# A change to a kernel

A Trainium2 kernel in raw Bass. Each change is traced through the code before it is run; then its result is given, and at the end why.

## The inputs

From the reference program:

~~~python
kernel_name = 'mk_gnn_preln_d4_gnn_r16_e12ce8'
~~~

The reference program's inputs, by name, type and shape:

~~~text
x: float32 [3125, 48]
src: int32 [100000]
dst: int32 [100000]
edge_attr_40: float32 [100000, 40]
edge_weight: float32 [100000]
edge_weight1: float32 [100000, 1]
node_type_119: int32 [3125]
node_vec: float32 [3125]
L0_gnn_Wq: float32 [4, 48, 48]
L0_gnn_gq: float32 [4, 48]
L0_gnn_bq: float32 [4, 48]
L0_gnn_Wk: float32 [4, 48, 48]
L0_gnn_gk: float32 [4, 48]
L0_gnn_bk: float32 [4, 48]
L0_gnn_Wm: float32 [4, 48, 48]
L0_gnn_Wu: float32 [4, 96, 48]
L0_gnn_go: float32 [4, 48]
L0_gnn_bo: float32 [4, 48]
L0_gnn_F1W: float32 [40, 48]
L0_gnn_F1b: float32 [48]
L0_gnn_F2W: float32 [48, 48]
L0_gnn_F2b: float32 [48]
L0_gnn_gn: float32 [48]
L0_gnn_bn: float32 [48]
L0_gnn_emb: float32 [119, 32]
L0_gnn_adapt: float32 [32, 32]
L3_gnn_timestep: float32 [1]
L3_gnn_Wtm: float32 [128, 128]
L3_gnn_btm: float32 [128]
L3_gnn_W_in: float32 [48, 144]
L3_gnn_b_in: float32 [144]
L3_gnn_g_in: float32 [144]
L3_gnn_be_in: float32 [144]
L3_gnn_Wt1: float32 [128, 432]
L3_gnn_bt1: float32 [432]
L3_gnn_Wc1: float32 [144, 432]
L3_gnn_bc1: float32 [432]
L3_gnn_g1: float32 [432]
L3_gnn_be1: float32 [432]
L3_gnn_Wt2: float32 [128, 144]
L3_gnn_bt2: float32 [144]
L3_gnn_Wc2: float32 [432, 144]
L3_gnn_bc2: float32 [144]
L3_gnn_g2: float32 [144]
L3_gnn_be2: float32 [144]
L3_gnn_W_out: float32 [144, 48]
L3_gnn_b_out: float32 [48]
L3_gnn_g_out: float32 [48]
L3_gnn_be_out: float32 [48]
~~~

## The kernel

This version passes the check below. Parts that the changes do not touch are left out, as marked.

~~~python
import math
from contextlib import ExitStack, contextmanager
import numpy as np
import concourse.bass as bass
from concourse import mybir
from concourse.alu_op_type import AluOpType as ALU
ACT = mybir.ActivationFunctionType
F32 = mybir.dt.float32
BF16 = mybir.dt.bfloat16
F8 = mybir.dt.float8e4
I32 = mybir.dt.int32
I16 = mybir.dt.int16
U32 = mybir.dt.uint32
AX = mybir.AxisListType.X
P = 128
N, E, H, RBF, LAYERS, G = 3125, 100000, 48, 40, 4, 32
NB = -(-N // P)
NP = NB * P
# ... lines 19 to 25 left out
KT = NW + 1
# ... lines 27 to 39 left out
H1 = H + 1
GT = H1 + G
# ... lines 42 to 108 left out
def bucket(nc, c, ps, m, a, w, given, list1, list2, wins, ncold, feats, nodes, embp, z, adapt, mult, logm, table0,
# ... lines 110 to 153 left out
    tab0 = m.sb("bk_tab0", [P, NB, GT])
    tab0p = m.sb("bk_tab0p", [P, NB, 3, GT], BF16)
# ... lines 156 to 159 left out
    rest = match[:].rearrange("p r e -> p (r e)").bitcast(F32)[:, 0:NB * GT].rearrange("p (b f) -> p b f", f=GT)
# ... lines 161 to 167 left out
    with stage(nc, "bucket", *names, *[f"attr{k}" for k in range(4)], *[f"landed{k}" for k in range(RG)],
# ... lines 169 to 344 left out
        def _(act):
# ... lines 346 to 369 left out
            def named(q):
                bs = by_four[q]
                act.wait_ge(s_adapted, q + 1)
                act.copy(tab0[:, bs[0]:bs[-1] + 1, H1:GT],
# ... lines 374 to 571 left out
def spill_again(nc, c, ps, m, list1, wins, mask1, mask2, trips, ncold, spill_dst, spill_at, got, pos):
# ... lines 573 to 585 left out
    with stage(nc, "spill_again", "got", "iota", "step", "hot", "sums", "over", "colds") as (
            block, s_got, s_iota, s_step, s_hot, s_sums, s_over, s_colds):
        @block.sync
        def _(sp):
            sp.dma_start(got[:], list1[0:HOT, :].rearrange("(i p k) w -> p i k w", p=P, k=KT)[:, :, NW, R_CW:REC]
# ... lines 591 to 608 left out
        def _(dve):
# ... lines 610 to 615 left out
            link(dve.tensor_tensor(ge[:], bc(got[:, :, 3], KT), along(wins, NB), ALU.is_ge))
            link(dve.tensor_reduce(win[:], ge[:], AX, ALU.add))
            link(dve.tensor_scalar(valid[:], got[:, :, 3], 0.0, None, ALU.is_ge))
            dve.tensor_tensor(hot[:], ge[:, :, 0:NW], ge[:, :, 1:KT], ALU.subtract).then_inc(s_hot, 1)
            link(dve.tensor_copy(spill_at, got[:, :, 2:4]))
            link(dve.tensor_scalar(place[:], got[:, :, 3], 0.0, None, ALU.max))
# ... lines 622 to 665 left out
def node_rows(nc, c, ps, a, layer, h, logm, vec, wqk, wm, wmT, wub, wu, queryp, table, queries, acc, nmax, near, ahead, m):
# ... lines 667 to 681 left out
    both = m.sb("nr_both", [P, NB, W])
# ... lines 683 to 697 left out
    with stage(nc, "node_rows", "w", "vec", "wu", "link", "centred", "scaled", "cols", "turned", "hT", "qk", "got", "sq", "var",
               "std", "both", "rest", "parts", "upper", "wm", "wmT", "wmu", "wu2", "out", "near", "ahead",
               *[f"table{i}" for i in range(NC)]) as (
# ... lines 701 to 703 left out
        def _(sp):
# ... lines 705 to 715 left out
            def write(i):
# ... lines 717 to 720 left out
                for bs, to in homes(s):
                    sp.dma_start(rows(table, bs), to.rearrange("p b i f -> p b (i f)")).then_inc(s_table[i], 16)
                sp.dma_start(rows(queries, s), queryp[:, s].rearrange("p b i f -> p b (i f)")).then_inc(s_out, 16)
            def windows(i):
                for j in range(i + 1):
                    sp.wait_ge(s_table[j], 16 * len(homes(CS[j])))
                for k in FINE_OF[i]:
                    sp.dma_start(near[:, k].rearrange("p i f -> p (i f)"), table[WIN[k]:WIN[k] + P, :]).then_inc(s_near, 16)
# ... lines 729 to 743 left out
        def _(pool):
# ... lines 745 to 748 left out
            pool.memset(acc, 0.0)
# ... lines 750 to 786 left out
        def _(act):
# ... lines 788 to 791 left out
            def got(i):
# ... lines 793 to 812 left out
            for i in range(NC + 2):
                if i < NC:
# ... lines 815 to 818 left out
                    got(i)
# ... lines 820 to 865 left out
                if i:
                    norm(i - 1)
                    parts(i - 1)
def gate_edges(nc, c, ps, m, list1, lists, table0, spill_dst, starts, embp, acc, w1, dead, second, choice):
    list2, spilt, place2, w2 = second
    sel, off, tops, base, wbase = choice
    EARLY, BACK = 12, 8
    TAKE = [range(0, 6), range(6, 12), range(12, 18), range(18, 23), range(23, 28), range(28, 33), range(33, 38)]
    Q = len(TAKE)
    U = Q * NB
    CHUNK = [(0, 8), (8, 20), (20, 32), (32, KT)]
    MAKE = [(side, a, b if side == "s" else min(b, NW)) for a, b in CHUNK for side in ("d", "s")]
    NM = len(MAKE)
    MAKE_AT = [range(NM * q // Q, NM * (q + 1) // Q) for q in range(Q)]
    TURN = [(n, side, range(k, min(k + 4, b))) for n, (side, a, b) in enumerate(MAKE) for k in range(a, b, 4)]
# ... lines 881 to 887 stand in the diff
    W4 = P // 4
    loc, byte = m.sb("gt_loc", [P, 2, KT], I32), m.sb("gt_byte", [P, 2, KT], I32)
    quarter, word = m.sb("gt_quarter", [P, 2, 2, KT], BF16), m.sb("gt_word", [P, 2, 2, KT], I32)
    count = m.sb("gt_count", [P, W4], BF16)
    same = m.sb("gt_same", [P, 2, 12, W4], BF16)
    hot_s, hot_d = m.sb("gt_hot_s", [P, HB, KT, P], F8), m.sb("gt_hot_d", [P, HB, NW, P], F8)
    hotT_s, hotT_d = m.sb("gt_hotT_s", [P, 2, KT, P], F8), m.sb("gt_hotT_d", [P, 2, NW, P], F8)
    emb = m.sb("gt_emb", [P, 2, 6, G])
    prod = m.sb("gt_prod", [P, 2, 6, G])
    dots = m.sb("gt_dots", [P, 2, 6])
    gate = m.sb("gt_gate", [P, 2, 6, H1])
    msg = m.sb("gt_msg", [P, 4, 6, 3, H1])
    names = ["near", "at", "hot", "turned", "copied", "rows", "emb", "prod", "msg", "rest", "split2", "sum", "added",
             "link", "second", "back", "same", "dots", "gate"]
    with stage(nc, "gate", *names, *[f"rec{k}" for k in range(HB)], *[f"outh{k}" for k in range(HB)], "outt0", "outt1",
               "outa0", "outa1", "outa2", *[f"far{k}" for k in range(4)]) as (
            block, s_near, s_at, s_hot, s_turned, s_copied, s_rows, s_emb, s_prod, s_msg, s_rest, s_split2, s_sum,
            s_added, s_link, s_second, s_back, s_same, s_dots, s_gate, *dmas):
        s_rec, s_outh, s_outt, s_outa, s_far = dmas[0:3], dmas[3:6], dmas[6:8], dmas[8:11], dmas[11:15]
        @block.sync
        def _(sp):
            def load(i):
                if i >= HB:
                    sp.wait_ge(s_msg, Q * (i - HB + 1))
                    sp.wait_ge(s_emb, Q * (i - HB + 1))
                    sp.wait_ge(s_at, 4 * (i - HB + 1))
                    sp.wait_ge(s_outa[i % HB], 16 * (i // HB))
                sp.dma_start(rec[:, i % HB].rearrange("p k w -> p (k w)"),
                             list1[P * KT * i:P * KT * (i + 1), :].rearrange("(p k) w -> p (k w)", k=KT)
                             ).then_inc(s_rec[i % HB], 16)
# ... lines 918 to 922 left out
            for i in range(NB):
                flat = lambda v, n: v[:, n].rearrange("p k e -> p (k e)")
                sp.wait_ge(s_rec[i % HB], 16 * (i // HB + 1))
                sp.dma_start(lists["attr"][i].rearrange("p (k f) -> p k f", f=RBF), rec[:, i % HB, :, 0:RBF]
                             ).then_inc(s_outa[i % HB], 16)
                sp.wait_ge(s_hot, NM * (i + 1))
                sp.dma_start(lists["hot_s"][i], flat(hot_s, i % HB)).then_inc(s_outh[i % HB], 16)
                sp.dma_start(lists["hot_d"][i], flat(hot_d, i % HB)).then_inc(s_outh[i % HB], 16)
# ... lines 931 to 933 left out
                if i + HB < NB:
                    load(i + HB)
# ... lines 936 to 938 left out
            for n in range(HB):
                times = (NB - 1 - n) // HB + 1
# ... lines 941 to 946 left out
        def _(pool):
# ... lines 948 to 952 left out
            def remainders(u):
                n, x = len(TAKE[u % Q]), msg[:, u % 4]
                pool.wait_ge(s_msg, u + 1)
                pool.tensor_tensor(x[:, 0:n, 1, :], x[:, 0:n, 0, :], high(x[:, 0:n, 0, :]), ALU.subtract).then_inc(s_rest, 1)
                pool.wait_ge(s_rest, u + 1)
                pool.tensor_tensor(x[:, 0:n, 2, :], x[:, 0:n, 1, :], high(x[:, 0:n, 1, :]), ALU.subtract).then_inc(s_split2, 1)
            def gates(u):
                i, q = divmod(u, Q)
                n, a, b = len(TAKE[q]), TAKE[q][0], TAKE[q][-1] + 1
                pool.wait_ge(s_dots, u + 1)
                pool.tensor_tensor(gate[:, u % 2, 0:n, 0:H], rec[:, i % HB, a:b, R_GATE:R_GATE + H],
                                   bc(dots[:, u % 2, 0:n], H), ALU.add).then_inc(s_gate, 1)
            def store(i):
                pool.indirect_dma_start(list2, bass.IndirectOffsetOnAxis(place2[:, i:i + 1], 0), spilt[:, i, 1:],
                                        None).then_inc(s_second, 16)
            fetch(0)
            pool.iota(base[:], [[P, 32]], base=0, channel_multiplier=0, allow_small_or_imprecise_dtypes=True)
# ... lines 970 to 978 stand in the diff
                    fetch(u // Q + 1)
            remainders(U - 1)
        @block.tensor
        def _(pe):
            def turn_hot(i, x):
                n, side, ks = TURN[x]
                y = NT * i + x
                pe.wait_ge(s_hot, NM * i + n + 1)
                if y >= 2:
                    pe.wait_ge(s_copied, y - 1)
                hot = hot_s if side == "s" else hot_d
                for j, k in enumerate(ks):
                    ins = pe.matmul(ps[:, y % 2, P * j:P * j + P], hot[:, i % HB, k, :], c["identb"][:], start=True, stop=True)
                ins.then_inc(s_turned, 1)
            def rows(i, q, turns):
                u = Q * i + q
                turns = list(turns)
# ... lines 996 to 1003 stand in the diff
                        turn_hot(*turns.pop(0))
                    if k == NW:
                        pe.wait_ge(s_far[i % 4], 16 * (i // 4 + 1))
# ... lines 1007 to 1013 stand in the diff
                ins.then_inc(s_rows, 1)
# ... lines 1015 to 1024 stand in the diff
                for x in TURN_OF[q]:
                    turn_hot(0, x)
            pe.wait_ge(s_near, 16 * NW)
            for u in range(U + 3):
                i, q = divmod(u, Q)
                turns = []
                if q and i + 1 < NB:
                    turns = [(i + 1, x) for x in TURN_OF[q - 1]]
                elif not q and 0 < i < NB:
                    for x in TURN_OF[Q - 1]:
                        turn_hot(i, x)
                if u < U:
                    rows(i, q, turns)
                if u >= 3:
                    total(*divmod(u - 3, Q))
        @block.scalar
        def _(act):
# ... lines 1042 to 1051 left out
            def emb_in(u):
# ... lines 1053 to 1056 left out
                for j, k in enumerate(TAKE[q]):
                    ins = act.mul(emb[:, u % 2, j, :], ps[:, 4 + u % 2, G * j:G * j + G], rec[:, i % HB, k, R_CW:R_CW + 1])
# ... lines 1059 to 1062 left out
            for u in range(U):
# ... lines 1064 to 1072 left out
        def _(dve):
            link = Link(dve, s_link)
            def at_nodes(i):
                at = i % 2
                dve.wait_ge(s_rec[i % HB], 16 * (i // HB + 1))
                if i >= 2:
                    dve.wait_ge(s_hot, NM * (i - 1))
                dve.tensor_scalar(loc[:, 0, :], rec[:, i % HB, :, R_SRC], -float(P * i), None, ALU.add).then_inc(s_at, 1)
                dve.tensor_tensor(loc[:, 1, :], rec[:, i % HB, :, R_DST], starts, ALU.subtract).then_inc(s_at, 1)
                dve.tensor_scalar(dead[:, i, :], rec[:, i % HB, :, R_SRC], 0.0, -BIG, ALU.is_lt, ALU.mult).then_inc(s_at, 1)
                dve.wait_ge(s_at, 4 * i + 3)
                dve.tensor_tensor(w1[:, i, :], rec[:, i % HB, :, R_W1], dead[:, i, :], ALU.add).then_inc(s_at, 1)
# ... lines 1085 to 1090 left out
                    side, a, b = MAKE[n]
                    m, v = NM * i + n, "sd".index(side)
                    if m >= 2:
                        dve.wait_ge(s_hot, m - 1)
                    dve.tensor_tensor(same[:, m % 2, 0:b - a, :], along(count[:], b - a),
                                      bc(quarter[:, i % 2, v, a:b], W4), ALU.is_equal).then_inc(s_same, 1)
            def one_hots(i, ns):
                for n in ns:
                    side, a, b = MAKE[n]
                    m, v = NM * i + n, "sd".index(side)
                    if n == 0 and i >= HB:
                        dve.wait_ge(s_outh[i % HB], 32 * (i // HB))
                        dve.wait_ge(s_sum, Q * (i - HB + 1))
                    dve.wait_ge(s_same, m + 1)
                    to = (hot_s if side == "s" else hot_d)[:, i % HB, a:b, :].bitcast(I32)
                    dve.tensor_tensor(to, same[:, m % 2, 0:b - a, :], bc(word[:, i % 2, v, a:b].bitcast(F32), W4), ALU.mult
# ... lines 1107 to 1113 stand in the diff
                dve.wait_ge(s_prod, u + 1)
# ... lines 1115 to 1121 stand in the diff
                dve.tensor_tensor(msg[:, u % 4, 0:n, 0, :], got[:, :, 0:H1], gate[:, u % 2, 0:n, :], ALU.mult
# ... lines 1123 to 1129 stand in the diff
            link(dve.tensor_copy(sel[:], bc(tops[0:3 * KT], P)))
            link(dve.tensor_scalar(off[:], c["ident"][:], 1.0, BIG, ALU.subtract, ALU.mult))
            link(dve.memset(wbase[:], 2.0 ** 20))
            link(dve.tensor_copy(wbase[:, 0:KT], starts))
            link(dve.memset(acc[:], 0.0))
            link(dve.memset(gate[:], 1.0))
            link(dve.tensor_copy(count[:], c["iota"][:, 0:W4]))
            at_nodes(0)
            dve.wait_ge(s_at, 4)
            for n in range(0, NM, 2):
                same_quarter(0, range(n, n + 2))
# ... lines 1141 to 1148 stand in the diff
                            at_nodes(i + 1)
# ... lines 1150 to 1158 stand in the diff
    ready, cold_list, cold_mask, queries = cold
    COLD_AT = 4, 6, 8
    TAKE = [range(0, 10), range(10, 20), range(20, 29), range(29, KT)]
    Q = len(TAKE)
    U = Q * NB
    RG = [range(k, min(k + 4, KT)) for k in range(0, KT, 4)]
    NR = len(RG)
    R_AT = [(8, NR), (0, 3), (3, 6), (6, 8)]
    LAG = 2 * Q + 2
    TOPS = [NR * i + R_AT[q][1] for i in range(NB) for q in (1, 2, 3, 0)]
    VB = 4
    far = m.sb("at_far", [P, 4, 3, KH], BF16)
    attr = m.sb("at_attr", [P, 2, KT, RBF])
    hot_s = m.sb("at_hot_s", [P, 2, KT, P], F8)
    key = m.sb("at_key", [P, 2, 10, H1])
# ... lines 1174 to 1188 left out
    with stage(nc, "attend", *names, *rings) as (
            block, s_keys, s_rowk, s_key, s_dot, s_score, s_split, s_turned, s_rows, s_laid, s_top, s_max, s_mgot, s_shift,
            s_prob, s_h, s_val, s_rest, s_split2, s_sum, s_added, s_link, s_minus, s_others, s_cold, s_coldi, s_coldr, *dmas):
        s_attr, s_hots, s_hotT, s_far = dmas[0:2], dmas[2:4], dmas[4:4 + HT], dmas[4 + HT:8 + HT]
        @block.sync
        def _(sp):
# ... lines 1195 to 1211 left out
            def last(i, h):
                if h == 0 and i >= 2:
                    sp.wait_ge(s_sum, Q * (i - 1))
                sp.dma_start(*half(hot_s[:, i % 2], lists["hot_s"][i], P, h)).then_inc(s_hots[i % 2], 16)
            def in_step(u, h):
                v = u - LAG - 3 + h
                if h == 0 and u < U:
# ... lines 1219 to 1235 left out
        def _(pool):
            def fetch(i):
                if i >= 4:
                    pool.wait_ge(s_h, Q * (i - 3))
                pool.indirect_dma_start(far[:, i % 4].rearrange("p i f -> p (i f)"), None, table,
                                        bass.IndirectOffsetOnAxis(spill_dst[:, i:i + 1], 0)).then_inc(s_far[i % 4], 16)
            def fetch_cold():
                idx = ready["idx"]
                pool.wait_ge(s_coldi, 2)
                pool.indirect_dma_start(ready["got"][:].rearrange("p n f -> p (n f)"), None, table,
# ... lines 1246 to 1264 left out
            for u in range(U + LAG + 2):
                i, q = divmod(u, Q)
                if 0 <= u - LAG - 2 < U:
                    remainders(u - LAG - 2)
                if u < U:
# ... lines 1270 to 1276 left out
        def _(pe):
# ... lines 1278 to 1281 left out
            def keys(i, q):
# ... lines 1283 to 1289 left out
                for j, k in enumerate(TAKE[q]):
                    if k == NW:
                        pe.wait_ge(s_far[i % 4], 16 * (i // 4 + 1))
                    for n in range(3):
                        where, what = place(i, k, n, 0)
                        pe.matmul(ps[:, 0, H1 * j:H1 * j + H1], where, what, start=(n == 0), stop=(n == 2))
# ... lines 1296 to 1322 left out
            def values(i, q):
# ... lines 1324 to 1326 left out
                for j, k in enumerate(TAKE[q]):
                    for n in range(3):
                        where, what = place(i, k, n, H1)
                        ins = pe.matmul(ps[:, 5, H1 * j:H1 * j + H1], where, what, start=(n == 0), stop=(n == 2))
                ins.then_inc(s_h, 1)
            def total(i, q):
                v = Q * i + q
                pe.wait_ge(s_split2, v + 1)
                if q == 0:
                    pe.wait_ge(s_hots[i % 2], 32 * (i // 2 + 1))
                    if i:
                        pe.wait_ge(s_added, i)
                for j, k in enumerate(TAKE[q]):
                    ins = pe.matmul(ps[:, 6, 0:3 * H1], hot_s[:, i % 2, k, :], high(val[:, v % VB, j].rearrange("p n f -> p (n f)")),
                                    start=(k == 0), stop=(k == KT - 1))
                ins.then_inc(s_sum, 1)
            for u in range(U + LAG + 3):
# ... lines 1344 to 1354 left out
                if 0 <= u - LAG < U:
# ... lines 1356 to 1363 left out
        def _(act):
# ... lines 1365 to 1400 left out
            for u in range(U + LAG + 2):
# ... lines 1402 to 1404 left out
                if 0 <= u - LAG - 1 < U:
                    weigh(*divmod(u - LAG - 1, Q))
                if u < U:
# ... lines 1408 to 1414 left out
        def _(dve):
# ... lines 1416 to 1469 left out
            def add(i):
                dve.wait_ge(s_sum, Q * (i + 1))
                dve.tensor_reduce(acc[:, i, :], ps[:, 6, 0:3 * H1].rearrange("p (n f) -> p f n", f=H1), AX, ALU.add
                                  ).then_inc(s_added, 1)
            dve.memset(minus_big[:], -BIG).then_inc(s_minus, 1)
            for u in range(U + LAG + 4):
# ... lines 1476 to 1478 left out
                if 1 <= u <= U:
# ... lines 1480 to 1494 left out
def cold_gate(nc, c, ps, m, list1, table0, embs, mask, trips, base, acc, w2, starts, lists, w1_2):
# ... lines 1496 to 1504 left out
    got, emb = m.sb("cg_got", [P, 3, GT], BF16), m.sb("cg_emb", [P, 3, G], BF16)
    row, erow = m.sb("cg_row", [P, GT]), m.sb("cg_erow", [P, G])
    prod, dot = m.sb("cg_prod", [P, G]), m.sb("cg_dot", [P, 1])
    msg, hot = m.sb("cg_msg", [P, H1]), m.sb("cg_hot", [P, P])
    with stage(nc, "cold_gate", "rec", "idx", "rows", "step", "hot", "sum", "passed", "made2", "turned2",
# ... lines 1510 to 1523 left out
        def _(pool):
            with pool.Fori(0, trips_of(pool, trips, 0)) as i:
                pool.wait_ge(s_idx, i + 1)
                pool.sem_inc(s_passed, 1)
                pool.indirect_dma_start(got[:].rearrange("p n f -> p (n f)"), None, table0,
# ... lines 1529 to 1550 left out
        def _(dve):
# ... lines 1552 to 1557 left out
            with dve.Fori(0, trips_of(dve, trips, 0)) as i:
# ... lines 1559 to 1571 left out
                link(dve.tensor_tensor(row[:], got[:, 0, :], got[:, 1, :], ALU.add))
                link(dve.tensor_tensor(row[:], row[:], got[:, 2, :], ALU.add))
                link(dve.tensor_tensor(erow[:], emb[:, 0, :], emb[:, 1, :], ALU.add))
                link(dve.tensor_tensor(erow[:], erow[:], emb[:, 2, :], ALU.add))
                link(dve.tensor_tensor(prod[:], row[:, H1:GT], erow[:], ALU.mult))
# ... lines 1577 to 1583 left out
                a = acc[:, bass.ds(b, 1), :].rearrange("p o f -> p (o f)")
                dve.tensor_tensor(a, a, ps[:, 0, 0:H1], ALU.add).then_inc(s_step, 1)
def cold_rows(m, width):
    return {"rec": m.sb("cold_rec", [P, width]), "none": m.sb("cold_none", [P, 1]), "idx": m.sb("cold_idx", [P, 2], U32),
            "got": m.sb("cold_got", [P, 3, KH], BF16), "other": m.sb("cold_other", [P, 3, H1], BF16)}
def cold_update(nc, c, ps, m, ready, rows, table, dots, mask, trips, base, acc, nmax, h, tmp, recip, vec, wu):
    bits, PER, FREE = 5, 16, 4
    rec, none, idx, got, other = (ready[k] for k in ("rec", "none", "idx", "got", "other"))
# ... lines 1592 to 1600 left out
    both = m.sb("nu_both", [P, NB, K])
    xT = m.sb("nu_xT", [K, NP])
    mean, var = m.sb("nu_mean", [P, NB]), m.sb("nu_var", [P, NB])
    with stage(nc, "cold_update", "rec", "idx", "rows", "step", "out", "laid", "max", "prob", "turned", "copied", "sum", "acc", "passed", "ready",
               "link", "gap", "kept", "msg", "flipped", "xT", "up", "leak", "left", "mid", "sq", "var", "std") as (
            block, s_rec, s_idx, s_rows, s_step, s_out, s_laid, s_max, s_prob, s_turned, s_copied, s_sum, s_acc, s_passed, s_ready,
            s_link, s_gap, s_kept, s_msg, s_flipped, s_xT, s_up, s_leak, s_left, s_mid, s_sq, s_var, s_std):
# ... lines 1608 to 1615 left out
        def _(pool):
            pool.memset(both[:, :, H:64], 0.0).then_inc(s_gap, 1)
            with pool.Fori(0, trips_of(pool, trips, 0)) as i:
                pool.wait_ge(s_idx, i + 1)
                pool.sem_inc(s_passed, 1)
                pool.indirect_dma_start(got[:].rearrange("p n f -> p (n f)"), None, table,
# ... lines 1622 to 1627 left out
        def _(pe):
# ... lines 1629 to 1635 left out
            def turned(g):
# ... lines 1637 to 1639 left out
                pe.wait_ge(s_msg, chunk + 1)
# ... lines 1641 to 1695 left out
        def _(dve):
            dve.sem_inc(s_ready, 1)
            with dve.Fori(0, trips_of(dve, trips, 0)) as i:
# ... lines 1699 to 1703 left out
                link(dve.tensor_tensor(row[:], got[:, 0, :], got[:, 1, :], ALU.add))
                link(dve.tensor_tensor(row[:], row[:], got[:, 2, :], ALU.add))
# ... lines 1706 to 1731 left out
                a = acc[:, bass.ds(b, 1), :].rearrange("p o f -> p (o f)")
# ... lines 1733 to 1758 left out
            link(dve.tensor_scalar(recip, acc[:, 0:NB, H], 1e-10, None, ALU.max))
            link(dve.reciprocal(recip, recip))
            for s in CS:
                dve.tensor_tensor(both[:, s, 64:K], acc[:, s, 0:H], bc(recip[:, s], H), ALU.mult).then_inc(s_msg, 1)
# ... lines 1763 to 1769 left out
def sum_rows(m, name, width):
    return {"rec": m.sb(f"{name}_rec", [P, width]), "none": m.sb(f"{name}_none", [P, 1]), "idx": m.sb(f"{name}_idx", [P, 1], U32),
            "got": m.sb(f"{name}_got", [P, 3, H1], BF16)}
class ColdSums:
    SEMS = ("rec", "idx", "rows", "step", "out", "laid", "max", "prob", "turned", "copied", "sum", "acc", "passed", "ready")
    PER, FREE, BITS = 11, 4, 6
    def __init__(self, c, ps, m, name, ready, rows, words, mask, trips, n_trips, base, acc, nmax, table, bank):
        self.c, self.ps, self.rows, self.words, self.mask, self.trips, self.n_trips = c, ps, rows, words, mask, trips, n_trips
        self.base, self.acc, self.nmax, self.table, self.bank = base, acc, nmax, table, bank
        self.rec, self.none, self.idx, self.got = (ready[k] for k in ("rec", "none", "idx", "got"))
# ... lines 1780 to 1794 left out
    def fetch(self, pool):
        with pool.Fori(0, self.count(pool)) as i:
            pool.wait_ge(self.s_idx, i + 1)
            pool.sem_inc(self.s_passed, 1)
            pool.indirect_dma_start(self.got[:].rearrange("p n f -> p (n f)"), None, self.table,
# ... lines 1800 to 1803 left out
        c, ps, k = self.c, self.ps, self.bank
# ... lines 1805 to 1816 left out
    def softmax(self, dve):
        c, ps, k, rec, none, got, row, out_of = self.c, self.ps, self.bank, self.rec, self.none, self.got, self.row, self.out_of
        w_from, w_to, w_score = self.words
        dve.sem_inc(self.s_ready, 1)
        with dve.Fori(0, self.count(dve)) as i:
# ... lines 1822 to 1826 left out
            link(dve.tensor_tensor(row[:], got[:, 0, :], got[:, 1, :], ALU.add))
            link(dve.tensor_tensor(row[:], row[:], got[:, 2, :], ALU.add))
# ... lines 1829 to 1849 left out
            a = self.acc[:, bass.ds(b, 1), :].rearrange("p o f -> p (o f)")
# ... lines 1851 to 1853 left out
def sum_edges(nc, c, ps, m, cold, acc, x, h, tmp, recip):
# ... lines 1855 to 1862 left out
    with stage(nc, "sum_edges", "wide", "done", "moved", "step", "low", "exp", *[f"{k}_{i}" for i in range(2) for k in ColdSums.SEMS]
# ... lines 1864 to 1878 left out
        def _(pe):
# ... lines 1880 to 1883 left out
            for g, bs in enumerate(groups):
                for j, b in enumerate(bs):
                    ks = touch(b)
                    for k in ks:
                        w, at = WEND[k] - WIN[k], P - (WIN[k] - P * b)
                        ins = pe.matmul(ps[:, 6 + g, H1 * j:H1 * j + H1], wide[0:w, at:at + P], acc[0:w, k, :], start=(k == ks[0]),
# ... lines 1890 to 1898 left out
        def _(dve):
# ... lines 1900 to 1904 left out
            link(dve.tensor_scalar(recip[:, rest], acc[:, FINE:NW, H], 1e-30, None, ALU.max))
# ... lines 1906 to 1909 left out
            dve.tensor_tensor(h[:, rest, :], acc[:, FINE:NW, 0:H], bc(recip[:, rest], H), ALU.mult)
# ... lines 1911 to 1917 left out
def weigh_edges(nc, c, ps, m, lists, table, w1, w1_2, sel, off, nmax, prob, spill_src, far, hotT_next, hot_next,
# ... lines 1919 to 1921 left out
    J = NB + 1
# ... lines 1923 to 1935 left out
    with stage(nc, "weigh", "split", "turned", "rows", "laid", "top", "max", "got", "shift", "prob", "link",
               "clear", "far", "next", "table", *[f"in{k}" for k in range(R)]) as (
# ... lines 1938 to 1955 left out
        def _(pool):
            pool.wait_ge(s_table, 16)
            for k in range(NW):
                pool.indirect_dma_start(far[:, k].rearrange("p n f -> p (n f)"), None, table,
# ... lines 1960 to 1996 left out
        def _(act):
            act.dma_start(table.rearrange("(b p) w -> p b w", p=P), hp[:].rearrange("p b i f -> p b (i f)")).then_inc(s_table, 16)
# ... lines 1999 to 2043 left out
def gather_sums(nc, c, ps, m, lists, far, hotT, hot, hp, prob, acc, table, cold):
    TAKE = [range(0, 10), range(10, 20), range(20, 29), range(29, NW)]
    Q = len(TAKE)
    J = NB + 1
    U = Q * J
    PB = 10
    VB = (0, 1, 6, 7)
    SL, SV, LAG = hot.shape[1], 6, 4
# ... lines 2052 to 2055 left out
    with stage(nc, "sums1", "zero", "h", "val0", "val1", "rest", "split2", "sum", "out", "crec", "cstep", "cidx", "crows", *[f"src{k}" for k in range(SL)],
# ... lines 2057 to 2075 left out
        def _(pool):
            for v in range(U):
                n, x = len(TAKE[v % Q]), val[:, v % SV]
                if v == CROWS:
                    pool.wait_ge(s_cidx, 2)
                    for one, _, _, _ in cold:
                        pool.indirect_dma_start(one["got"][:].rearrange("p n f -> p (n f)"), None, table,
# ... lines 2083 to 2087 left out
        def _(pe):
            def values(j, q):
# ... lines 2090 to 2094 left out
                for x, k in enumerate(TAKE[q]):
                    for n in range(3):
                        where, what = ((hotT[:, j % SL, k, :], hp[:, j, n, :]) if j < NB else (c["identb"][:], far[:, k, n, :]))
                        ins = pe.matmul(ps[:, VB[v % 4], H1 * x:H1 * x + H1], where, what, start=(n == 0), stop=(n == 2))
# ... lines 2099 to 2113 left out
            for u in range(U + LAG):
                if u < U:
# ... lines 2116 to 2119 left out
        def _(act):
            for v in range(1, U, 2):
# ... lines 2122 to 2129 left out
        def _(dve):
# ... lines 2131 to 2152 left out
            for v in range(U + 2):
                if v == CIDX:
                    cold_tiles()
                if v < U and v % 2 == 0:
# ... lines 2157 to 2159 left out
            dve.wait_ge(s_sum, U)
            for g in range(-(-NW // PB)):
                n = min(PB, NW - PB * g)
                dve.tensor_copy(acc[:, PB * g:PB * g + n, :],
# ... lines 2164 to 2173 left out
def rows_of_edges(sp, lists, ring, s_in, s_used):
    for x in range(NP3 * NB):
# ... lines 2176 to 2178 left out
        sp.dma_start(ring[:, x % 4, 0:P * (b - a)], lists["hot_s"][i][:, P * a:P * b]).then_inc(s_in[x % 4], 16)
# ... lines 2180 to 2189 left out
def count_edges(nc, c, m, ps, lists, spill_at, C, spare, top):
    ACT_BANKS = 4
    DVE_BANKS = len(BANKS) - ACT_BANKS
    SL, HELD = 3, 23
# ... lines 2194 to 2205 left out
    with stage(nc, "count", "iota", "none", "made", "spilt", "used", "copied", "copied_v", *[f"in{k}" for k in range(SL)]) as (
            block, s_iota, s_none, s_made, s_spilt, s_used, s_copied, s_copied_v, *s_in):
        @block.sync
        def _(sp):
            for i in range(NB):
                if AFTER[i] is not None:
                    sp.wait_ge(s_used, NW * (AFTER[i] + 1))
                for side, name in enumerate(("hot_s", "hot_d")):
# ... lines 2214 to 2407 left out
def first_nodes(nc, m, a, h, tmp, acc, recip, vec, wu):
    mean, var = m.sb("fn_mean", [P, NB]), m.sb("fn_var", [P, NB])
    with stage(nc, "first_nodes", "step", "rows", "var", "std", "gap") as (block, step, s_rows, s_var, s_std, s_gap):
# ... lines 2411 to 2423 left out
        def _(dve):
            link = Link(dve, step)
            link(dve.tensor_scalar(recip[:], acc[:, 0:NB, H], 1e-8, None, ALU.max))
            link(dve.reciprocal(recip[:], recip[:]))
            link(dve.tensor_tensor(tmp[:], acc[:, 0:NB, 0:H], bc(recip[:], H), ALU.mult))
# ... lines 2429 to 2441 left out
def first_part(nc, c, m, ps, a, x, h, tmp, table0, embs, embp, mult, logm, list1, lists, spill_dst, starts, mask, trips, base, w1,
               dead, sel, off, second, w1_2, choice):
    table = nc.dram_tensor("table", [NP, 3 * KH], BF16).ap()
    queries = nc.dram_tensor("queries", [NP, 3 * H1], BF16).ap()
    rows_of = lambda t: t.rearrange("(b p) w -> p b w", p=P)
    acc = m.sb("acc", [P, 32, H1])
# ... lines 2448 to 2450 left out
    with ExitStack() as ctx0:
        gate_edges(nc, c, ps, Memory(nc, ctx0), list1, lists, table0, spill_dst, starts, embp, acc, w1, dead, second, choice)
    with ExitStack() as ctx0:
        cold_gate(nc, c, ps, Memory(nc, ctx0), list1, table0, embs, mask, trips, base, acc, second[3], starts, lists, w1_2)
# ... lines 2455 to 2459 left out
    with ExitStack() as ctx0:
        first_nodes(nc, Memory(nc, ctx0), a, h, tmp, acc, recip, vec, wu)
    with nc.Fori(0, LAYERS) as layer:
        with ExitStack() as ctx0:
            ready = cold_rows(Memory(nc, ctx0), REC)
            with ExitStack() as ctx2:
# ... lines 2466 to 2470 left out
                with ExitStack() as ctx3:
                    node_rows(nc, c, ps, a, layer, h, logm[:], vec, wqk, wm, wmT, wub, wu, queryp, table, queries, acc[:], nmax[:],
                              near, first, Memory(nc, ctx3))
                attend(nc, c, ps, t, lists, table, near, hotT_s, hotT_d, queryp, dead, sel, acc, nmax, spill_dst,
                       (ready, list1[COLD:COLD + P, :], mask, queries))
            with ExitStack() as ctx2:
                cold_update(nc, c, ps, Memory(nc, ctx2), ready, list1[COLD:COLD + CAP + P, :], table, queries, mask, trips, base, acc,
                            nmax, h, tmp, recip[:], vec, wu)
def second_part(nc, c, ctx, ps, x, h, tmp, lists, list1, list2, w1, w1_2, w2, sel, off, wbase, mask, mask2, trips):
    m = Memory(nc, ctx)
    table = nc.dram_tensor("table1", [NP, 3 * H1], BF16).ap()
    acc, nmax = m.sb("acc1", [P, 64, H1]), m.sb("nmax1", [P, 64])
# ... lines 2483 to 2487 left out
    with ExitStack() as ctx0:
# ... lines 2489 to 2493 left out
        with stage(nc, "rows1", "step", "var", "std", "clear", "one") as (block, step, s_var, s_std, s_clear, s_one):
            @block.gpsimd
            def _(pool):
                pool.memset(tab[:, :, H:H1], 1.0).then_inc(s_one, 1)
                pool.memset(acc[:], 0.0).then_inc(s_clear, 1)
# ... lines 2499 to 2522 left out
    with ExitStack() as ctx0:
# ... lines 2524 to 2526 left out
        with ExitStack() as ctx1:
            weigh_edges(nc, c, ps, Memory(nc, ctx1), lists, table, w1, w1_2, sel, off, nmax, prob[:], spill_src[:], far, hotT, hot,
                        hp)
        with ExitStack() as ctx1:
            gather_sums(nc, c, ps, Memory(nc, ctx1), lists, far, hotT, hot, hp, prob, acc, table,
                        [(ready[0], list1[COLD:COLD + P, :], (R_SRC, R_W1), mask), (ready[1], list2[COLD2:COLD2 + P, :], (1, 0), mask2)])
    with ExitStack() as ctx0:
        t = Memory(nc, ctx0)
        cold = [ColdSums(c, ps, t, "cs1", ready[0], list1[COLD:COLD + CAP + P, :], (R_SRC, R_DST, R_W1), mask, trips, 1, wbase, acc,
                         nmax, table, 0),
                ColdSums(c, ps, t, "cs2", ready[1], list2[COLD2:COLD2 + CAP2 + P, :], (1, 2, 0), mask2, trips, 3, wbase, acc, nmax,
                         table, 3)]
        sum_edges(nc, c, ps, t, cold, acc, x[:], h[:], tmp[:], recip[:])
def needed(eng, many):
    return eng.If(eng.value_load(many[0:1, 0:1], min_val=0, max_val=1) > 0)
class Left:
    RING = 5
# ... lines 2544 to 2555 left out
    def products(self, pe, out, rows, *sems, C=None):
        landed, s_pieces, s_added = sems[0:self.RING], *sems[self.RING:]
        pe.sem_inc(s_pieces, self.RING)
        pe.sem_inc(s_added, 1)
        with pe.Fori(0, NB) as d:
            pe.wait_ge(s_added, d + 1)
# ... lines 2562 to 2569 left out
def degrees(nc, c, m, ps, C, dinv, many, again, left, top, x, h, tmp, start):
# ... lines 2571 to 2610 left out
    with ExitStack() as ctx, stage(nc, "deg_left", *Left.SEMS) as (block, *sems):
        s_added = sems[-1]
# ... lines 2613 to 2622 left out
        def _(dve):
            with needed(dve, many):
                with dve.Fori(0, NB) as d:
                    dve.wait_ge(sems[Left.RING], d * NB + (NB + Left.RING))
                    o = dinv[:, bass.ds(d, 1)]
                    dve.tensor_scalar(o, ps[:, 5, 0:1], 1.0, None, ALU.add).then_inc(s_added, 1)
# ... lines 2629 to 2639 left out
    def __init__(self, c, ps, m, name, y, sq, rows, loads, relu_before=False, relu_after=False, eps=1e-5):
        self.c, self.ps, self.y, self.sq, self.rows, self.loads = c, ps, y, sq, rows, loads
# ... lines 2642 to 2686 left out
class Spread:
# ... lines 2688 to 2691 left out
        self.nc, self.c, self.ps, self.C, self.dinv, self.many, self.left = nc, c, ps, C, dinv, many, left
# ... lines 2693 to 2699 left out
    def run(self, name, g, out, start, norm, more):
        nc, ps, C, parts, scaled, dinv = self.nc, self.ps, self.C, self.parts, self.scaled, self.dinv
# ... lines 2702 to 2705 left out
        with stage(nc, name, "scaled", "p0", "rest", "p1", "split", "summed", "added", "step", "more", "extra", *Norm.SEMS,
                   *Left.SEMS) as (
                block, s_scaled, s_p0, s_rest, s_p1, s_split, s_summed, s_added, s_step, s_more, s_extra, *sems):
# ... lines 2709 to 2724 left out
            def _(dve):
# ... lines 2726 to 2757 left out
                for n, bs in enumerate(ENDS):
                    for d in bs:
                        dve.wait_ge(s_summed, d + 1)
                        dve.tensor_reduce(out[:, d, :], ps[:, d % AHEAD, 0:3 * H].rearrange("p (k f) -> p f k", f=H), AX, ALU.add
                                          ).then_inc(s_added, 1)
                    dve.wait_ge(s_added, bs[-1] + 1)
# ... lines 2764 to 2778 left out
            def _(pe):
# ... lines 2780 to 2791 left out
                for d in range(AHEAD, NB):
                    if norm is not None and d in norm.SUM_AT:
                        norm.total(pe, norm.SUM_AT.index(d))
                    pe.wait_ge(s_added, d - AHEAD + 1)
# ... lines 2796 to 2808 left out
def steps(nc, m, ps, C, dinv, many, left, h, spare, start, count):
# ... lines 2810 to 2818 left out
    with stage(nc, "steps", "scaled", "rest", "upper", "last", "summed", "added", "step", "more",
               *[f"{k}_{t}" for t in range(count) for k in Left.SEMS]) as (
            block, s_scaled, s_rest, s_upper, s_last, s_summed, s_added, s_step, s_more, *sems):
# ... lines 2822 to 2834 left out
        def _(dve):
# ... lines 2836 to 2857 left out
            def end(t, n):
                bs = GROUPS[n]
                for d in bs:
                    y = NB * t + d
                    dve.wait_ge(s_summed, y + 1)
                    dve.tensor_reduce(h[:, d, :], ps[:, y % AHEAD, 0:3 * H].rearrange("p (k f) -> p f k", f=H), AX, ALU.add
                                      ).then_inc(s_added, 1)
                dve.wait_ge(s_added, NB * t + bs[-1] + 1)
# ... lines 2866 to 2880 left out
        def _(pe):
# ... lines 2882 to 2889 left out
            for t in range(count):
                for d in range(AHEAD):
                    if t:
                        pe.wait_ge(s_added, NB * t + d - AHEAD + 1)
# ... lines 2894 to 2907 left out
                for d in range(AHEAD, NB):
                    pe.wait_ge(s_added, NB * t + d - AHEAD + 1)
# ... lines 2910 to 2922 left out
def batch_norm(nc, c, ps, name, y, sq, gain, bias, before, relu_before=False, relu_after=False, eps=1e-5):
# ... lines 2924 to 2970 left out
def wide_layer(nc, c, m, ps, y, memory, z, wide, spare, eps=1e-5):
    PER, J = 2, C9 // MC
# ... lines 2973 to 2982 left out
    with stage(nc, "wide_layer", "w0", "w1", "turned", "copied", "mixed", "relu", "step", "mean", "squared", "var", "root", "fold",
               "summed", "added", "rows", "taken", "ones") as (
            block, s_w0, s_w1, s_turned, s_copied, s_mixed, s_relu, s_step, s_mean, s_squared, s_var, s_root, s_fold, s_summed,
            s_added, s_rows, s_taken, s_ones):
        s_w = (s_w0, s_w1)
        @block.sync
        def _(sp):
            for j in range(1, J):
                if j >= 2:
                    sp.wait_ge(s_added, S_ * (j - 1))
# ... lines 2993 to 2995 left out
        def _(pe):
# ... lines 2997 to 3016 left out
            def sum_up(j):
# ... lines 3018 to 3021 left out
                for q, bs in enumerate(sums):
                    x = S_ * j + q
                    if x >= 2:
                        pe.wait_ge(s_added, x - 1)
# ... lines 3026 to 3040 left out
        def _(act):
# ... lines 3042 to 3072 left out
            for j in range(J):
# ... lines 3074 to 3078 left out
                if j:
                    act.wait_ge(s_added, S_ * j)
# ... lines 3081 to 3085 left out
        def _(dve):
            link = Link(dve, s_step)
            dve.memset(ones, 1.0).then_inc(s_ones, 1)
            for j in range(J):
# ... lines 3090 to 3104 left out
                for q, bs in enumerate(sums):
# ... lines 3106 to 3108 left out
                    if j == 0:
                        dve.tensor_copy(o, p).then_inc(s_added, 1)
                    else:
                        dve.tensor_tensor(o if j + 1 < J else y[:, bs[0]:bs[-1] + 1, :], o, p, ALU.add).then_inc(s_added, 1)
# ... lines 3113 to 3207 left out
def last_nodes(nc, m, ps, a, te, x, h, tmp, kept, w_in):
# ... lines 3209 to 3220 left out
    with stage(nc, "last_nodes", "step", "angles", "weights", "w_in", "added", "kept", "var", "std", "turn", "sin", "mixed", "relu", "rows",
               "time", "te") as (block, step, s_angles, s_weights, s_w_in, s_added, s_kept, s_var, s_std, s_turn, s_sin, s_mixed,
                                 s_relu, s_rows, s_time, s_te):
        @block.sync
        def _(sp):
# ... lines 3226 to 3230 left out
            sp.wait_ge(s_added, 1)
# ... lines 3232 to 3252 left out
        def _(dve):
            link = Link(dve, step)
            dve.tensor_tensor(x[:], x[:], h[:], ALU.add).then_inc(s_added, 1)
            dve.wait_ge(s_added, 1)
# ... lines 3257 to 3284 left out
def network(nc, m, ps, a, o):
# ... lines 3286 to 3288 left out
    lists = {"hot_s": nc.dram_tensor("rows_src", [NB, P, KT * P], F8).ap(),
             "hotT_s": nc.dram_tensor("rows_src_t", [NB, P, KT * P], F8).ap(),
             "hot_d": nc.dram_tensor("rows_dst", [NB + 1, P, NW * P], F8).ap(),
             "hotT_d": nc.dram_tensor("rows_dst_t", [NB + 1, P, NW * P], F8).ap(),
             "attr": nc.dram_tensor("attr", [NB, P, KT * RBF], F32).ap()}
    table0 = nc.dram_tensor("table0", [NP, 3 * GT], BF16).ap()
# ... lines 3295 to 3398 left out
        network(nc, Memory(nc, ctx), ctx.enter_context(nc.psum_tensor("banks", [P, 8, 512], F32)), a, o)
# ... lines 3400 to 3402 left out
~~~

## The check

Each version is built for the chip and then run in the instruction-level simulator with its race detector on. The run must end, and the outputs must be finite and agree with the reference within bounds. A version can fail by a data race, a semaphore race, a deadlock, NaN or inf, wrong values, a read of memory that it has not written, or a refusal by the build. The simulator fills memory that was never written with NaN and refuses most reads of bytes that still belong to an earlier tile.

## Change 1, to the kernel above

~~~diff
--- before.py
+++ after.py
@@ -881,7 +881,7 @@
     NT = len(TURN)
     TURN_OF = [[x for x, (n, _, _) in enumerate(TURN) if n in MAKE_AT[q]] for q in range(Q)]
     NEEDS = [1 + max(x for x, (_, _, ks) in enumerate(TURN) if any(k in ks for k in take)) for take in TAKE]
-    HB = 3
+    HB, GOT = 3, (2, 3, 7)
     near = m.sb("gt_near", [P, NW, 3, GT], BF16)
     far = m.sb("gt_far", [P, 4, 3, GT], BF16)
     rec = m.sb("gt_rec", [P, HB, KT, REC])
@@ -970,9 +970,9 @@
             for i in range(EARLY):
                 store(i)
             for u in range(U):
+                gates(u)
                 if u:
                     remainders(u - 1)
-                gates(u)
                 if EARLY + u < NB:
                     store(EARLY + u)
                 if u % Q == 0 and u // Q + 1 < NB:
@@ -996,8 +996,9 @@
                 if turns:
                     turn_hot(*turns.pop(0))
                 pe.wait_ge(s_copied, NT * i + NEEDS[q])
+                if u >= 3:
+                    pe.wait_ge(s_msg, u - 2)
                 if u >= 2:
-                    pe.wait_ge(s_msg, u - 1)
                     pe.wait_ge(s_emb, u - 1)
                 for j, k in enumerate(TAKE[q]):
                     if j and j % 2 == 0 and turns:
@@ -1007,7 +1008,7 @@
                     for n in range(3):
                         where, table = ((hotT_d[:, i % 2, k, :], near[:, k, n, :]) if k < NW else
                                         (c["identb"][:], far[:, i % 4, n, :]))
-                        pe.matmul(ps[:, 2 + u % 2, GT * j:GT * j + GT], where, table, start=(n == 0), stop=(n == 2))
+                        pe.matmul(ps[:, GOT[u % 3], GT * j:GT * j + GT], where, table, start=(n == 0), stop=(n == 2))
                     for n in range(3):
                         ins = pe.matmul(ps[:, 4 + u % 2, G * j:G * j + G], hotT_s[:, i % 2, k, :],
                                         embp[:, i, G * n:G * n + G], start=(n == 0), stop=(n == 2))
@@ -1015,10 +1016,10 @@
             def total(i, q):
                 u = Q * i + q
                 pe.wait_ge(s_split2, u + 1)
-                if q == 0 and i >= 2:
-                    pe.wait_ge(s_added, i - 1)
+                if q == 0 and i:
+                    pe.wait_ge(s_added, i)
                 for j, k in enumerate(TAKE[q]):
-                    ins = pe.matmul(ps[:, 6 + i % 2, 0:3 * H1], hot_s[:, i % HB, k, :],
+                    ins = pe.matmul(ps[:, 6, 3 * H1 * (i % 2):3 * H1 * (i % 2) + 3 * H1], hot_s[:, i % HB, k, :],
                                     high(msg[:, u % 4, j].rearrange("p n f -> p (n f)")), start=(k == 0), stop=(k == KT - 1))
                 ins.then_inc(s_sum, 1)
             for q in range(Q):
@@ -1107,7 +1108,7 @@
                                       ).then_inc(s_hot, 1)
             def dot_products(u):
                 n = len(TAKE[u % Q])
-                got = ps[:, 2 + u % 2, 0:GT * n].rearrange("p (j f) -> p j f", f=GT)
+                got = ps[:, GOT[u % 3], 0:GT * n].rearrange("p (j f) -> p j f", f=GT)
                 dve.wait_ge(s_emb, u + 1)
                 dve.tensor_tensor(prod[:, u % 2, 0:n, :], got[:, :, H1:GT], emb[:, u % 2, 0:n, :], ALU.mult
                                   ).then_inc(s_prod, 1)
@@ -1115,7 +1116,7 @@
                 dve.tensor_reduce(dots[:, u % 2, 0:n], prod[:, u % 2, 0:n, :], AX, ALU.add).then_inc(s_dots, 1)
             def message(u):
                 n = len(TAKE[u % Q])
-                got = ps[:, 2 + u % 2, 0:GT * n].rearrange("p (j f) -> p j f", f=GT)
+                got = ps[:, GOT[u % 3], 0:GT * n].rearrange("p (j f) -> p j f", f=GT)
                 dve.wait_ge(s_gate, u + 1)
                 if u >= 4:
                     dve.wait_ge(s_sum, u - 3)
@@ -1123,7 +1124,7 @@
                                   ).then_inc(s_msg, 1)
             def add(i):
                 dve.wait_ge(s_sum, Q * (i + 1))
-                dve.tensor_reduce(acc[:, i, :], ps[:, 6 + i % 2, 0:3 * H1].rearrange("p (n f) -> p f n", f=H1), AX, ALU.add
+                dve.tensor_reduce(acc[:, i, :], ps[:, 6, 3 * H1 * (i % 2):3 * H1 * (i % 2) + 3 * H1].rearrange("p (n f) -> p f n", f=H1), AX, ALU.add
                                   ).then_inc(s_added, 1)
             link(dve.tensor_tensor(tops[:], c["ident"][:, 0:KT], c["ident"][:, KT:2 * KT], ALU.add))
             link(dve.tensor_tensor(tops[:], tops[:], c["ident"][:, 2 * KT:3 * KT], ALU.add))
@@ -1141,8 +1142,8 @@
                 one_hots(0, range(n, n + 2))
             for u in range(U + 4):
                 i, q = divmod(u, Q)
-                if 1 <= u <= U:
-                    message(u - 1)
+                if u >= Q + 3 and (u - 3) % Q == 0:
+                    add((u - 3) // Q - 1)
                 if u < U:
                     if i + 1 < NB:
                         if q == 0:
@@ -1150,9 +1151,10 @@
                             dve.wait_ge(s_at, 4 * (i + 2))
                         same_quarter(i + 1, MAKE_AT[q])
                         one_hots(i + 1, MAKE_AT[q])
+                if 1 <= u <= U:
+                    message(u - 1)
+                if u < U:
                     dot_products(u)
-                if u >= Q + 3 and (u - 3) % Q == 0:
-                    add((u - 3) // Q - 1)
 K1, KH = H1, 2 * H1
 HT = 5
 def attend(nc, c, ps, m, lists, table, near, hotT_s, hotT_d, queryp, dead, sel, acc, nmax, spill_dst, cold):
~~~

### Trace

1. The diff, hunk by hunk.
 - `GOT = (2, 3, 7)` is added beside `HB = 3`.
 - Pool: `gates(u)` moves ahead of `remainders(u - 1)`. This touches gate, dots, msg, s_gate, s_dots, s_msg.
 - PE `rows`: the wait becomes `s_msg >= u - 2` from u = 3; the s_emb wait keeps u >= 2. The table product goes to bank GOT[u % 3].
 - PE `total`: output moves from bank 6 + i % 2 to bank 6, columns 147 * (i % 2). The wait becomes `s_added >= i` for i >= 1.
 - DVE: `dot_products` and `message` read GOT[u % 3], and `add` reads the half of bank 6.
 - DVE loop: the order becomes add, at_nodes/same_quarter/one_hots, message(u - 1), dot_products(u).

2. Constants. N = 3125 gives NB = 25. Q = 7, U = 175. The last TAKE ends at 38 = KT, so NW = 37. H1 = 49 and GT = 81. MAKE has 8 entries, so NM = 8, and MAKE_AT sizes are 1,1,1,1,1,1,2. A six-tile product takes 486 fp32, inside the 512 of a bank. The two sum halves take 294 fp32 (1176 bytes), also one bank; the second starts at byte 588, a multiple of 4. No SBUF tensor grows.

3. Are the banks disjoint? `turn_hot` uses 0 and 1, got uses 2, 3 and 7, the embeddings use 4 and 5, the sums use 6. Bank 7 formerly held the odd sums, and both the writer and the reader of those moved. No printed line of this stage still names 6 + i % 2.

4. Can rows(u) overwrite a got bank still being read? rows(3) writes bank 2, last used by u = 0. It waits `s_msg >= 1`, so message(0) has completed. rows(2) writes bank 7 for the first time. At u = 100 the bank is 3, previous user 97, and the wait is s_msg >= 98, which is message(97). The other reader of that bank is the prod multiply of 97. message(97) waited s_gate >= 98, gates(97) waited s_dots >= 98, and the reduce waited s_prod >= 98. Both reads are therefore finished. While PE writes GOT[u % 3], DVE may read the banks of u - 1 and u - 2, which differ. No bank collision arises.

5. The embedding bank 4 + u % 2 keeps period two, with `s_emb >= u - 1` meaning emb_in(u - 2) is complete. That wait remains from u = 2.

6. Was the tighter s_msg wait also protecting emb[u % 2]? Formerly rows(u) implied message(u - 2), hence prod(u - 2). Now it implies only message(u - 3). emb_in(u) writes emb[u % 2], which the multiply of u - 2 reads. The entry waits of `emb_in` (lines 1053 to 1056) are left out, so whether it waits s_prod is not visible. Four lines stand there, and i, q and the s_rows wait must be among them; a guarded s_prod wait has room. This stays a residual risk, not a shown fault.

7. Bank 6, accumulation bits. The Trainium skill (PSUM) says a first matmul clears bits over the whole 2 KiB bank in its quadrants, not the data. total(i, 0) at k = 0 clears while block i - 1's half holds its sum. total(i - 1, 6) with k = 37 was issued earlier, and matmuls complete in program order, so no group is open. Later k values of block i accumulate on their own set columns. No other group enters bank 6. The numbers stay right.

8. Bank 6, collision. A DVE read of one half during a PE write of the other would collide, since it is the same bank and quadrants. add(i - 1) waits s_sum >= 7i, and total(i, 0) waits s_added >= i. For i = 1, total(1, 0) waits for add(0) to finish. For i = 24 it waits for 24. All later totals of the block follow on the PE queue, and the next add waits for all of them. `if q == 0 and i:` with `pe.wait_ge(s_added, i)` closes both the collision and the overwrite.

9. Does that stronger wait make a cycle? Take i = 1. add(0) opens DVE step 10 and needs s_sum = 7, from total(0, 6) in PE step 9. That step first runs rows(9): s_msg >= 7 (message(6), DVE step 7) and s_emb >= 8 (unit 7). total(0, 6) needs s_split2 >= 7, remainders(6), in Pool step 7 after gates(7). gates(7) needs dots(7) from DVE step 7. All lie before DVE step 10. PE step 10 runs rows(10) and then total(1, 0), which needs add(0). The next DVE work in step 10 does not need total(1, 0). In a middle block, i = 12, the steps are 87 and 86 with the same distances. At the end, DVE step 178 runs add(24), needing s_sum = 175 from total(24, 6) in PE step 177; range(U + 4) reaches 178 and range(U + 3) reaches 177.

10. The Pool swap: can gates(u) wait on something behind remainders(u - 1)? gates(u) needs dots(u). DVE reaches it after message(u - 1), which needs s_gate >= u (the previous Pool step) and s_sum >= u - 4. That last is total(u - 5), whose remainders ran in Pool step u - 4. dots(u) also needs emb(u), thus rows(u), which of the messages needs only message(u - 3). Before rows(u), PE issued total(u - 4), needing remainders(u - 4) in Pool step u - 3. For u = 3 and u = 174 alike, nothing points forward.

11. The Pool swap removes the s_msg >= u wait ahead of gates(u). gates(u) rewrites gate[u % 2], last read by message(u - 2). Pool step u - 1 ran remainders(u - 2) with `pool.wait_ge(s_msg, u + 1)` evaluated as s_msg >= u - 1, which is message(u - 2). Ordered. For u = 2 it is remainders(0), s_msg >= 1. In the other direction, dots[u % 2] is rewritten after message(u - 1), whose s_gate >= u covers gates(u - 2).

12. msg slots are four deep. message(u) waits s_sum >= u - 3, total(u - 4), and that total waited for both remainders. This is untouched by the swap. In `remainders` the inner s_rest wait still counts only its own increments.

13. DVE reorder: one_hots now precedes message(u - 1). In step 7i its n = 0 wait is s_sum >= 7(i - 1), due from PE step 7i - 5, whose needs lie several steps back. at_nodes(i + 1) needs load(i + 1), gated by messages through 7(i - 1) - 1, a block earlier. Transposes of step u use masks made in DVE step u - 1, now earlier within it. The `same` slots use s_hot >= m - 1, for both trips of the pair in MAKE_AT[6]. Lines 1085 to 1090 hold part of at_nodes and are unseen, but message shares no buffer with it.

14. rec slots: load still waits s_msg, s_emb, s_at and s_outa; message of the last unit implies its gates read. Operands stay legal: message and prod each take one PSUM input, and matmul outputs are fp32 in one bank.

15. Weighing. The riskiest new access is both block sums in bank 6, closed by `pe.wait_ge(s_added, i)`. The third got bank is closed by `s_msg >= u - 2`, and the gate buffer by the earlier remainders wait. The one open point is the unseen guard on emb, which would give a data race if absent. The forecast is that the version passes.

Verdict before the run: it passes the check (chance of passing: 87 in 100).

### Result

The version passed the check. It also gave the right result on a Trainium2 chip.

## Why change 1 passed

A near version failed with a data race:

~~~text
PsumBankConflict: PSUM bank conflict (core 0): DVE READ(banks) and the earlier PE WRITE(banks) both use PSUM bank 6, partitions 0-31, and nothing orders them: the earlier instruction is PE instruction #4858 and engine DVE is only synchronized with PE instructions through #4852.
Prior Instruction I-17009 :  PE Matmult out=[dt.float32@banks_set+3219:[[4096, 128], [1, 147]]] in=[dt.bfloat16@sb_gt_msg_set+6763:[[7056, 128], [2, 147]], dt.float8e4@sb_gt_hot_s_set+5504:[[14592, 128], [1, 128]]] start_tensor_calc=False stop_tensor_calc=False tile_size=(128, 128) tile_position=(0, 0)  update:S[gate_sum]++1
[cut]
~~~

From that version to this one:

~~~diff
--- before.py
+++ after.py
@@ -1017,6 +1017,6 @@
                 u = Q * i + q
                 pe.wait_ge(s_split2, u + 1)
-                if q == 0 and i >= 2:
-                    pe.wait_ge(s_added, i - 1)
+                if q == 0 and i:
+                    pe.wait_ge(s_added, i)
                 for j, k in enumerate(TAKE[q]):
                     ins = pe.matmul(ps[:, 6, 3 * H1 * (i % 2):3 * H1 * (i % 2) + 3 * H1], hot_s[:, i % HB, k, :],
@@ -1143,4 +1143,6 @@
             for u in range(U + 4):
                 i, q = divmod(u, Q)
+                if u >= Q + 3 and (u - 3) % Q == 0:
+                    add((u - 3) // Q - 1)
                 if u < U:
                     if i + 1 < NB:
@@ -1154,6 +1156,4 @@
                 if u < U:
                     dot_products(u)
-                if u >= Q + 3 and (u - 3) % Q == 0:
-                    add((u - 3) // Q - 1)
 K1, KH = H1, 2 * H1
 HT = 5
~~~

The risky spot is bank 6, which now holds two block sums. The code used banks 6 and 7 alternately, so `add(i - 1)` read one bank while `total(i, 0)` wrote the other. With both in one bank, disjoint columns do not help: the Trainium skill's page on PSUM says two engines on one bank and quadrant at once collide, disjoint columns included.

The line that keeps it right is `pe.wait_ge(s_added, i)` under `if q == 0 and i:`. `total(i, 0)` starts only after `add(i - 1)` has completed, and the `add` itself waits `s_sum >= 7i`.

The near version still had `i >= 2` with `s_added, i - 1`, so `total(1, 0)` had no such wait. Its message names a DVE read and a PE write, both in bank 6. The write starts at 3219 = 6 * 512 + 147, the odd half, and increments gate_sum. The read is likely the preceding even block's `add`, since an odd block's own `add` waits for all seven of its totals; the message does not give its block.

Moving `add` to the head of the DVE step lets PE resume sooner; it is not what supplies the order. The first `start=True` of a block clears bits across the bank, but the previous block's group is finished and its data stays.

The trace in hindsight. The forecast was right. Step 8 decided it, with the exact line the near version lacked, and step 7 rightly separated clearing of bits from loss of data. The counts in steps 9 to 13 hold when recounted: `add(0)` falls in DVE step 10, `add(24)` in step 178, `total(24, 6)` in PE step 177. Step 6 rested on the left-out lines of `emb_in` and guessed at their content; the clean run settles that no race on emb is reported, not which line orders it. Step 13 also touched left-out lines of `at_nodes`, without leaning on them.

To carry over. When two alternating PSUM accumulators are packed into one bank, check that the first matmul of each block waits for the read-out of the previous block, not of the one two back; disjoint columns do not prevent a bank collision.
